# A change to a kernel

A Trainium2 kernel in raw Bass for eight cores. Each change is traced through the code before it is run; then its result is given, and at the end why.

## The inputs

From the reference program:

~~~python
kernel_name = 'mk_seq_postln_d1_jaxref_1024_2b0b7f'
~~~

The reference program's inputs, by name, type and shape, before any split over the cores:

~~~text
L0_attn_x: float32 [4, 4096, 1024]
L0_attn_W_in: float32 [1024, 3072]
L0_attn_b_in: float32 [3072]
L0_attn_k0: float32 [1, 1024, 128]
L0_attn_k1: float32 [1, 1024, 128]
L0_attn_gamma: float32 [1024]
L0_attn_beta: float32 [1024]
L0_attn_W_out: float32 [1024, 1024]
L0_attn_b_out: float32 [1024]
L0_ffn_norm1_w: float32 [1024]
L0_ffn_w1: float32 [4096, 1024]
L0_ffn_act_scale: float32 [1]
L0_ffn_act_bias: float32 [1]
L0_ffn_norm2_w: float32 [4096]
L0_ffn_w2: float32 [1024, 4096]
~~~

## The kernel

This version passes the check below. Parts that the changes do not touch are left out, as marked.

~~~python
import numpy as np
import ml_dtypes
import concourse.bass as bass
import concourse.mybir as mybir
from concourse.bass_utils import run_bass_kernel_spmd
F32 = mybir.dt.float32
BF16 = mybir.dt.bfloat16
F16 = mybir.dt.float16
F8 = mybir.dt.float8e4
OP = mybir.AluOpType
ACT = mybir.ActivationFunctionType
AX = mybir.AxisListType.X
BFnp = ml_dtypes.bfloat16
D = 1024
OPROJ = 3072
HID = 4096
KS = 128
TILE = 128
NHALO = 2
NT = 16
NALL = NHALO + NT
NWELEM = float(HID * D)
LEAD = 8
def _host_consts():
    t = np.arange(256)[:, None]
    f = np.arange(128)[None, :]
    turn = t * (f + 0.5)
    def wrap(p):
        p = np.mod(p, 256.0)
        p = np.where(p >= 128.0, p - 256.0, p)
        return np.where(p == -128.0, 0.0, p)
# ... lines 32 to 36 left out
    def __init__(self, nc):
        self.nc = nc
        self.base = (nc.sbuf_base + 31) // 32 * 32
        self.total = nc.sbuf_top - self.base
        self.cur = 0
    def alloc(self, name, shape, dtype):
        per_part = int(np.prod(shape[1:])) * mybir.dt.size(dtype)
        off = (self.cur + 31) // 32 * 32
        self.cur = off + per_part
        assert self.cur <= self.total, \
            f"SBUF arena overflow at {name}: {self.cur} > {self.total}"
        return self.nc.alloc_sbuf_tensor_at(name, shape, dtype,
                                            offset=self.base + off)
def build_nc():
    nc = bass.Bass("TRN2", target_bir_lowering=False)
    def din(name, shape, dtype=F32):
        return nc.dram_tensor(name, shape, dtype, kind="ExternalInput").ap()
# ... lines 54 to 70 left out
    out_d = nc.dram_tensor("out", [NT * TILE, D], F32, kind="ExternalOutput").ap()
    sc_w2 = nc.dram_tensor("sc_w2", [128, 16 * D], F8, kind="Internal").ap()
    sc_nw2 = nc.dram_tensor("sc_nw2", [1, HID], BF16, kind="Internal").ap()
    sc_xp = nc.dram_tensor("sc_xp", [NT * TILE, D], BF16, kind="Internal").ap()
    ar = Arena(nc)
    A = ar.alloc
# ... lines 77 to 80 left out
    hm_s = A("hm_s", [128, NHALO], F32)
    gamma_s = A("gamma_s", [128, 8], F32)
    beta_s = A("beta_s", [128, 8], F32)
    cc = A("cc", [128, 4], F32)
    asab = A("asab", [128, 2], F32)
    wsum = [A(f"wsum{i}", [128, 32], F32) for i in range(2)]
    wq = [A(f"wq{i}", [128, 4], F32) for i in range(2)]
    ln = {p: A("ln" + p, [128, 5 * NALL], F32) for p in "12"}
    stat = A("stat", [128, 8 * NT], F32)
    ch = A("ch", [128, 8 * 2 * NT], F32)
# ... lines 91 to 97 left out
    o_wg = ar.cur
    Wg = [A(f"Wg{g}", [128, 8 * D], BF16) for g in range(3)]
    o_wo = ar.cur
    Wo = A("Wo", [128, 8 * D], BF16)
# ... lines 102 to 146 left out
    ar.cur = o_xr
    xp_t = [None] + [A(f"xp{i}", [128, D], BF16) for i in (1, 2)]
    out_t = [A(f"outb{i}", [128, D], F32) for i in range(2)]
    t1 = A("t1", [128, D], F32)
    xq1 = A("xq1", [128, D], BF16)
    xp_t[0] = A("xp0", [128, D], BF16)
# ... lines 153 to 161 left out
    def xr_b(j):
        return xr_head[j] if j < 3 else xr_own[(j - 3) % 6]
    def v_b(j):
        return v_head[j] if j < 5 else v_own[(j - 5) % 3]
    def xnT_b(j):
        return xnT_head[j] if j < 5 else xnT_own[(j - 5) % 4]
    from contextlib import ExitStack
    ctx = ExitStack()
    ps = [ctx.enter_context(nc.psum_tensor(f"ps{i}", [128, 1024], F32)) for i in range(4)]
    psT = [p.bitcast(BF16) for p in ps]
    def sem(name):
        return ctx.enter_context(nc.semaphore(name))
    def sems(name, n):
        return [sem(f"{name}{i}") for i in range(n)]
    from concourse.hw_specs import get_activation_tables
    sin_set = exp_set = None
    for _i, _funcs in enumerate(get_activation_tables(nc.m.arch).values()):
        fs = set(_funcs)
        if sin_set is None and ACT.Sin in fs:
            sin_set = _i
        if exp_set is None and {ACT.Identity, ACT.Square, ACT.Relu, ACT.Abs, ACT.Sign,
                                ACT.Ln, ACT.Exp}.issubset(fs):
            exp_set = _i
    MAGIC = 12582912.0
# ... lines 186 to 188 left out
    def half(i, h):
        return ps[i][:, h * 512:(h + 1) * 512]
# ... lines 191 to 193 left out
    gb_in, orow_ld = sem("gb_in"), sem("orow_ld")
    beta_set, beta_mm, wg_set = sem("beta_set"), sem("beta_mm"), sems("wg_set", 3)
    wo_in = sem("wo_in")
    stg_in = sems("stg_in", 5)
# ... lines 198 to 221 left out
    xnh_set, xnTh_set = sem("xnh_set"), sem("xnTh_set")
    sin_done, st1_set, st2_set, job_done, w2a_done = (sem(n) for n in (
        "sin_done", "st1_set", "st2_set", "job_done", "w2a_done"))
    sq1_set, rs1_set, relu_set, relu2_set, sq2_set, rs2_set = (sem(n) for n in (
        "sq1_set", "rs1_set", "relu_set", "relu2_set", "sq2_set", "rs2_set"))
    xnT_set, y2T_set, xq1T_set, xq2T_set = (sem(n) for n in (
        "xnT_set", "y2T_set", "xq1T_set", "xq2T_set"))
    st3_set, on_set = sem("st3_set"), sem("on_set")
    ones_set, xn_set, xg_set, xadd_set, xpo_set, h_set = (sem(n) for n in (
        "ones_set", "xn_set", "xg_set", "xadd_set", "xpo_set", "h_set"))
    rounded, w2_rounded = (sem(n) for n in ("rounded", "w2_rounded"))
    NJ = 112
    def job(k):
        return ("sum", 0, k) if k < 32 else ("sum", 1, k - 32) if k < 64 else \
            ("round", 0, k - 64) if k < 96 else ("keep", 1, k - 80)
    def jobs_of(i):
        return (8 * (i - 3), 8 * (i - 2)) if i < 17 else (NJ, NJ)
    def kept(k):
        return kept_out[k % 2], 16 * ((k - 96) // 2 + 1)
    mean_step = {8: 0, 13: 1}
    def w_piece(w, n):
        if w == 0:
            c, dc = divmod(n, 8)
            return (w1_t[dc * 128:(dc + 1) * 128, c * 1024:(c + 1) * 1024],
                    wq1[:, dc * HID + c * 1024:dc * HID + (c + 1) * 1024])
        return (w2_t[n * 128:(n + 1) * 128, :],
                (wq2a, wq2b)[n // 16][:, (n % 16) * D:(n % 16 + 1) * D])
    def has_v(i):
        return LEAD - 1 <= i and i + 1 < NALL
    ring = [("filt", 0), ("filt", 1), ("t1", 0), ("filt", 2), ("filt", 3), ("t1", 1), ("row", 0),
            ("v", 0), ("t1", 2), ("v", 1), ("t1", 3), ("row", 3), ("v", 2), ("t1", 4), ("v", 3),
            ("t1", 5), ("v", 4), ("t1", 6), ("v", 5), ("t1", 7), ("v", 6), ("row", 1), ("v", 7)]
    for i in range(1, NALL):
        ring += [("f1re", i), ("f1im", i), ("x1", i)]
        ring += [("row", 2)] if i == 2 else []
        ring += [("t2", i - 2)] if i >= 4 else []
        ring += [("v", i + 1)] if has_v(i) else []
        ring += [("i1", i)]
        ring += [("f2re", i - 1), ("f2im", i - 1)] if i >= 3 else []
        ring += [("o", i - 2)] if i >= 4 else []
        ring += [("x2", i - 1)] if i >= 3 else []
        ring += [("mean", mean_step[i])] if i in mean_step else []
        ring += [("t1", i + 2)] if LEAD <= i + 2 < NALL else []
        ring += [("i2", i - 1)] if i >= 3 else []
    ring += [("f2re", 17), ("f2im", 17), ("t3", 0), ("x2", 17), ("t2", 16), ("up", 0), ("i2", 17),
             ("o", 16), ("up", 1), ("t2", 17), ("up", 2), ("t3", 1), ("up", 3), ("o", 17)]
    slot = {use: n % 4 for n, use in enumerate(ring)}
    ring_tail = {slot[use]: use for use in ring[-4:]}
    row_nth = {0: 1, 3: 2, 1: 3, 2: 4}
    def read_out(kind, j):
        return {
            "row": (row_set, row_nth.get(j, 0)), "filt": (k_set, j + 1), "v": (v_raw, j + 1),
            "x1": (x1_set, j), "x2": (x2_set, j - 1),
            "f1re": (re1_set, j), "f1im": (P1_set, 4 * j),
            "f2re": (re2_set, j - 1), "f2im": (P2_set, 4 * j - 4),
            "i1": (y1_set, j), "i2": (y2_set, j - 1), "o": (r_set, j - 1),
            "mean": (scale_set, 3 * j + 1), "up": (relu_set, j + 1),
            "t1": xnT_ready(j), "t2": (y2T_set, j - 1), "t3": (xq1T_set, j + 1),
        }[kind]
    def up_slot(t, c):
        return slot["up", c] if t == 0 else c % 2
    def down_slot(t):
        return 2 if t < NT - 1 else 0
    turns = []
    for _t in range(1, NT):
        turns += [(_t - 1, 0), (_t - 1, 1), (_t - 1, 2), (_t - 1, 3)]
        turns += [(_t + 1, None)] if _t + 1 < NT else []
    turns += [(NT - 1, c) for c in range(4)]
    def turn_half(t, c):
        return psT[3][:, D * (turns.index((t, c)) % 2):D * (turns.index((t, c)) % 2) + D]
    def xn_ready(j):
        return (xnh_set, j + 1) if j < LEAD else (xn_set, j - LEAD + 1)
    def xnT_ready(j):
        return (xnTh_set, j + 1) if j < LEAD else (xnT_set, j - LEAD + 1)
    def xr_landed(j):
        return (xr_in[6 + j], 16) if j < 3 else (xr_in[(j - 3) % 6], 16 * ((j - 3) // 6 + 1))
    def xp_landed(t):
        return xp_in[t % 3], 16 * (t // 3 + 1)
    def lncol(pre, j, k):
        return ln[pre][:, 5 * j + k:5 * j + k + 1]
    def col(buf, n, t, i):
        return buf[:, n * t + i:n * t + i + 1]
    def xsrc(j):
        return x_halo[j * TILE:(j + 1) * TILE, :] if j < NHALO else \
            x_own[(j - NHALO) * TILE:(j - NHALO + 1) * TILE, :]
    def tensor_program(e):
        def pair(kind, j):
            n = ring.index((kind, j))
            if n >= 4:
                e.wait_ge(*read_out(*ring[n - 4]))
            return slot[kind, j]
        def row_beta(g):
            i = pair("row", g)
            if g == 0:
                e.wait_ge(beta_set, 1)
            else:
                e.wait_ge(win_in[g], 128)
            for c in range(8):
                if g == 0:
                    e.wait_ge(wv_in[c], 16)
                for h in range(2):
                    mm = e.matmul(half(i, h), beta_b[:, c * 128:(c + 1) * 128],
                                  Wg[g][:, c * D + h * 512:c * D + (h + 1) * 512],
                                  start=(c == 0), stop=False)
                mm.then_inc(beta_mm, 1)
        def row_bias(g):
            if g == 3:
                i = pair("row", g)
                e.wait_ge(orow_ld, 16)
            else:
                i = slot["row", g]
            if g == 0:
                e.wait_ge(ones_set, 2)
                e.wait_ge(row_ld, 16)
            for h in range(2):
                src = row_in[:, g * D + h * 512:g * D + (h + 1) * 512] if g < 3 else \
                    orow_in[:, h * 512:(h + 1) * 512]
                mm = e.matmul(half(i, h), ones_row[:], src, start=(g == 3), stop=True)
            mm.then_inc(row_mm, 1)
        def filters(k):
            e.wait_ge(kT_in[k], 16)
            e.wait_ge(sin_done, 1)
            for n in range(2):
                i = pair("filt", 2 * k + n)
                for h in range(2):
                    mm = e.matmul(half(i, h), sine[:, n * 128:(n + 1) * 128],
                                  kT[k][:, h * 512:(h + 1) * 512], start=True, stop=True)
                mm.then_inc(filt_mm, 1)
        def project(kind, j, g, done):
            i = pair(kind, j)
            for h in range(2):
                for c in range(8):
                    mm = e.matmul(half(i, h), xnT_b(j)[:, c * 128:(c + 1) * 128],
                                  Wg[g][:, c * D + h * 512:c * D + (h + 1) * 512],
                                  start=(c == 0), stop=(c == 7))
            mm.then_inc(done, 1)
        def turn(half_ps, src, done):
            for c in range(8):
                mm = e.transpose(half_ps[:, c * 128:(c + 1) * 128],
                                 src[:, c * 128:(c + 1) * 128], ident[:])
            mm.then_inc(done, 1)
        def turn_xn(j):
            i = pair("t1", j)
            if j == 0:
                e.wait_ge(ident_in, 16)
            e.wait_ge(*xn_ready(j))
            turn(psT[i][:, 0:D], xn[j % 2], xn_turn)
        def turn_y2(j):
            i = pair("t2", j)
            e.wait_ge(y2_set, j - 1)
            turn(psT[i][:, 0:D], y2, y2_turn)
        def turn_free(t, c):
            n = turns.index((t, c))
            if n < 2:
                e.wait_ge(*read_out(*ring_tail[3]))
            else:
                pt, pc = turns[n - 2]
                e.wait_ge(*((xq1T_set, pt + 1) if pc is None else (xq2T_set, 4 * pt + pc + 1)))
        def turn_xq1(t):
            if t < 2:
                half_ps = psT[pair("t3", t)][:, 0:D]
            else:
                half_ps = turn_half(t, None)
                turn_free(t, None)
            e.wait_ge(xq1_set, t + 1)
            turn(half_ps, xq1, xq1_turn)
        def turn_xq2(t, c):
            turn_free(t, c)
            e.wait_ge(xq2_set, 4 * t + c + 1)
            turn(turn_half(t, c), xq2o[c], xq2_turn)
        def proj_v(j):
            if j == 0:
                e.wait_ge(wg_set[0], 8)
            e.wait_ge(*xnT_ready(j))
            project("v", j, 0, v_mm)
        def proj_x1(j):
            if j == 1:
                e.wait_ge(wg_set[1], 8)
            project("x1", j, 1, x1_mm)
        def proj_x2(j):
            if j == NHALO:
                e.wait_ge(wg_set[2], 8)
            project("x2", j, 2, x2_mm)
        def transform(re, im, j, prev, cur, done):
            for kind, a, b in ((re, "f1a", "f1b"), (im, "f2a", "f2b")):
                i = pair(kind, j)
                for h in range(2):
                    s = slice(h * 512, (h + 1) * 512)
                    e.matmul(half(i, h), wf[a], prev[:, s], start=True, stop=False)
                    mm = e.matmul(half(i, h), wf[b], cur[:, s], start=False, stop=True)
                mm.then_inc(done, 1)
        def forward1(j):
            if j == 1:
                e.wait_ge(trig_set, 2)
                e.wait_ge(v_set, 2)
            else:
                e.wait_ge(v_raw, j + 1)
            transform("f1re", "f1im", j, v_b(j - 1), v_b(j), f1_mm)
        def forward2(j):
            e.wait_ge(y1_set, j)
            transform("f2re", "f2im", j, y1[(j - 1) % 3], y1[j % 3], f2_mm)
        def inverse(kind, j, ready, n, done):
            i = pair(kind, j)
            for k, w in enumerate(("i1", "i2")):
                e.wait_ge(ready, n + k + 1)
                for h in range(2):
                    s = slice(h * 512, (h + 1) * 512)
                    mm = e.matmul(half(i, h), wf[w], Pb[k][:, s], start=(k == 0),
                                  stop=(k == 1), skip_group_check=True)
            mm.then_inc(done, 1)
        def project_out(j):
            i = pair("o", j)
            if j == NHALO:
                e.wait_ge(wo_in, 128)
            e.wait_ge(y2T_set, j - 1)
            for h in range(2):
                for c in range(8):
                    mm = e.matmul(half(i, h), y2T[:, c * 128:(c + 1) * 128],
                                  Wo[:, c * D + h * 512:c * D + (h + 1) * 512],
                                  start=(c == 0), stop=(c == 7))
            mm.then_inc(o_mm, 1)
        def mean(w):
            i = pair("mean", w)
            e.wait_ge(tot_set, w + 1)
            e.matmul(ps[i][:, 0:1], ones_sq[:], wq[w][:, 0:1], start=True,
                     stop=True).then_inc(mean_mm, 1)
# ... lines 448 to 460 left out
                    o = dc * HID + c * 1024 + h * 512
                    mm = e.matmul(half(i, h), xq1T[t % 2][:, dc * 128:(dc + 1) * 128],
                                  wq1[:, o:o + 512], start=(dc == 0), stop=(dc == 7))
            mm.then_inc(up_mm, 1)
        def down(t, c):
            i = down_slot(t)
            if c == 0:
                if t == 0:
                    e.wait_ge(*read_out(*ring_tail[2]))
                elif t < NT - 1:
                    e.wait_ge(add_set, t)
                else:
                    e.wait_ge(relu_set, 4 * t + 3)
            if t == 0 and c < 2:
                e.wait_ge(w2a_done, 8 * (c + 1))
            elif t == 0 and c == 2:
                e.wait_ge(wq2b_in, 32)
            e.wait_ge(xq2T_set, 4 * t + c + 1)
            for h in range(2):
                for q in range(8):
                    n = c * 8 + q
                    o = (n % 16) * D + h * 512
                    mm = e.matmul(half(i, h), xq2T[c][:, q * 128:(q + 1) * 128],
                                  (wq2a, wq2b)[n // 16][:, o:o + 512],
                                  start=(c == 0 and q == 0), stop=(c == 3 and q == 7),
                                  skip_group_check=True)
            mm.then_inc(down_mm, 1)
        filters(0)
        turn_xn(0)
        filters(1)
        turn_xn(1)
        row_beta(0)
        proj_v(0)
        turn_xn(2)
        row_bias(0)
        proj_v(1)
        turn_xn(3)
        row_bias(3)
        proj_v(2)
        turn_xn(4)
        proj_v(3)
        turn_xn(5)
        proj_v(4)
        turn_xn(6)
        proj_v(5)
        turn_xn(7)
        proj_v(6)
        row_beta(1)
        row_bias(1)
        proj_v(7)
        for i in range(1, NALL):
            forward1(i)
            proj_x1(i)
            if i == 2:
                row_beta(2)
                row_bias(2)
            if i >= 4:
                turn_y2(i - 2)
            if has_v(i):
                proj_v(i + 1)
            inverse("i1", i, G1_set, 2 * (i - 1), i1_mm)
            if i >= 3:
                forward2(i - 1)
            if i >= 4:
# ... lines 525 to 527 left out
            if i in mean_step:
                mean(mean_step[i])
            if LEAD <= i + 2 < NALL:
                turn_xn(i + 2)
            if i >= 3:
# ... lines 533 to 572 left out
    def vector_program(e):
        for i, val in enumerate((1e-5, 1e-8, -MAGIC)):
            e.memset(cc[:, i:i + 1], val).then_inc(cc_set, 1)
        def row(g):
            dst, scale = (brow[g], 1.0) if g < 3 else (bo, 0.5)
            e.tensor_scalar(dst[:], ps[slot["row", g]][:], scale, None, OP.mult)._wait_ge(
                row_mm, row_nth[g]).then_inc(row_set, 1)
        def beta_cols():
            e.tensor_scalar(beta_b[:].rearrange("p (c r) -> p c r", c=8),
                            beta_s[:].unsqueeze(2).to_broadcast([128, 8, 128]), 1.0, None,
                            OP.mult)._wait_ge(gb_in, 32).then_inc(beta_set, 1)
        def scale_wv():
            for c in range(8):
                w = Wg[0][:, c * D:(c + 1) * D]
                e.tensor_scalar(w, w, gamma_s[:, c:c + 1], None, OP.mult)._wait_ge(
                    beta_mm, c + 1).then_inc(wg_set[0], 1)
        def tables():
            e.tensor_scalar(trig[:, 0:512], sine[:, 0:512], 1.0, None, OP.mult)._wait_ge(
                sin_done, 1).then_inc(trig_set, 1)
            e.tensor_scalar(trig[:, 512:768], sine[:, 512:768], 1.0 / 128.0, None,
                            OP.mult).then_inc(trig_set, 1)
        def filters(k):
            for n in range(2):
                e.tensor_scalar(Ktab[k][n][:], ps[slot["filt", 2 * k + n]][:], 1.0, None,
                                OP.mult)._wait_ge(filt_mm, 2 * k + n + 1).then_inc(k_set, 1)
        def normalise(j):
            if j >= 2:
                e.wait_ge(xn_turn, j - 1)
            e.tensor_scalar(xn[j % 2][:], xr_b(j)[:], lncol("1", j, 3), lncol("1", j, 4), OP.mult,
                            OP.add)._wait_ge(st1_set, 5 * (j + 1)).then_inc(xnh_set, 1)
        def take_xnT(j):
            e.tensor_scalar(xnT_b(j)[:], psT[slot["t1", j]][:, 0:D], 1.0, None, OP.mult)._wait_ge(
                xn_turn, j + 1).then_inc(xnTh_set, 1)
        def eval_v(j):
            if j >= LEAD:
                e.wait_ge(f1_mm, 2 * (j - 2))
            if j == 0:
                e.wait_ge(row_set, 1)
                e.wait_ge(small_in, 48)
            e.tensor_tensor(v_b(j)[:], ps[slot["v", j]][:], brow[0][:], OP.add)._wait_ge(
                v_mm, j + 1).then_inc(v_raw, 1)
            if j < NHALO:
                e.tensor_scalar(v_b(j)[:], v_b(j)[:], hm_s[:, j:j + 1], None, OP.mult)._wait_ge(
                    v_raw, j + 1).then_inc(v_set, 1)
        def eval_x1(j):
            if j >= 2:
                e.wait_ge(y1_set, j - 1)
            if j == 1:
                e.wait_ge(row_set, 3)
            e.tensor_tensor(x1_b[:], ps[slot["x1", j]][:], brow[1][:], OP.add)._wait_ge(
                x1_mm, j).then_inc(x1_set, 1)
        def eval_x2(j):
            if j >= 3:
                e.wait_ge(y2_set, j - 2)
            else:
                e.wait_ge(row_set, 4)
            e.tensor_tensor(x2_b[:], ps[slot["x2", j]][:], brow[2][:], OP.add)._wait_ge(
                x2_mm, j - 1).then_inc(x2_set, 1)
        def take_y2T(j):
            if j > NHALO:
                e.wait_ge(o_mm, j - 2)
            e.tensor_scalar(y2T[:], psT[slot["t2", j]][:, 0:D], 1.0, None, OP.mult)._wait_ge(
                y2_turn, j - 1).then_inc(y2T_set, 1)
        def products(k, j):
            n, mm, done = ((j, f1_mm, P1_set), (j - 1, f2_mm, P2_set))[k]
            copied, summed = ((re1_set, G1_set), (re2_set, G2_set))[k]
            C, I = Ktab[k]
# ... lines 640 to 648 left out
        def products1(j):
            if j == 1:
                e.wait_ge(k_set, 4)
            elif j < 4:
                e.wait_ge(i1_mm, j - 1)
            else:
                e.wait_ge(i2_mm, j - 3)
            products(0, j)
        def products2(j):
            if j < 17:
                e.wait_ge(i1_mm, j + 1)
            else:
                e.wait_ge(i2_mm, 15)
            products(1, j)
        def gate1(j):
            if j >= 4:
                e.wait_ge(f2_mm, 2 * (j - 3))
            e.wait_ge(x1_set, j)
            e.tensor_tensor(y1[j % 3][:], ps[slot["i1", j]][:], x1_b[:], OP.mult)._wait_ge(
                i1_mm, j).then_inc(y1_set, 1)
        def gate2(j):
            if j > NHALO:
                e.wait_ge(y2_turn, j - 2)
            e.wait_ge(x2_set, j - 1)
            e.tensor_tensor(y2[:], ps[slot["i2", j]][:], x2_b[:], OP.mult)._wait_ge(
                i2_mm, j - 1).then_inc(y2_set, 1)
        def residual(j):
            b = xr_b(j)
            e.wait_ge(xadd_set, j - 1)
            e.scalar_tensor_tensor(b[:], b[:], 2.0, ps[slot["o", j]][:], OP.mult,
                                   OP.add)._wait_ge(o_mm, j - 1).then_inc(r_set, 1)
        def mean_a(w):
            e.reduce_sum(wq[w][:, 0:1], wsum[w][:], axis=AX)._wait_ge(
                job_done, 32 * (w + 1)).then_inc(tot_set, 1)
        def mean_b(w):
            i = slot["mean", w]
            e.tensor_scalar(wq[w][:, 2:3], ps[i][:, 0:1], 1.0 / NWELEM, 1e-5, OP.mult,
                            OP.max)._wait_ge(mean_mm, w + 1).then_inc(scale_set, 1)
            e.reciprocal(wq[w][:, 1:2], wq[w][:, 2:3])._wait_ge(
                scale_set, 3 * w + 1).then_inc(scale_set, 1)
            e.tensor_scalar(wq[w][:, 3:4], wq[w][:, 2:3], -1.0, None,
                            OP.mult).then_inc(scale_set, 1)
        n16 = [0]
        chain_n = [0]
        def round_to(dst, src, m_col, ready, k, qs, ds):
            q = q16[n16[0] % 2]
            n16[0] += 1
            e.tensor_scalar(q[:], src, m_col, 1536.0, OP.mult, OP.add)._wait_ge(
                ready, k).then_inc(qs[0], 1)
            e.tensor_scalar(dst[:], q[:], -1536.0, None, OP.add)._wait_ge(*qs).then_inc(ds, 1)
        def scale_chain(t, pre, amax, w, rs_set, m_set):
            rs, c, ic, m, kk = (col(ch, 8, 2 * t + pre, i) for i in range(1, 6))
            n = chain_n[0]
            chain_n[0] += 3
            e.tensor_scalar(c, amax, rs, 1e-5, OP.mult, OP.max)._wait_ge(
                rs_set, 2 * t + 2).then_inc(chain_set, 1)
            e.reciprocal(ic, c)._wait_ge(chain_set, n + 1).then_inc(chain_set, 1)
            e.tensor_scalar(m, ic, rs, 127.0, OP.mult, OP.mult)._wait_ge(
                chain_set, n + 2).then_inc(chain_set, 1)
            e.tensor_scalar(kk, c, wq[w][:, 2:3], 1.0 / 127.0, OP.mult, OP.mult).then_inc(m_set, 1)
        def quant1(t):
            am = col(stat, 8, t, 1)
            if t == 0:
                e.wait_ge(nw1_in, 16)
                e.wait_ge(xpo_set, 12)
            e.tensor_tensor(t1[:], xp_t[t % 3][:], nw1r[:], OP.mult)._wait_ge(
                *xp_landed(t)).then_inc(t1_set, 1)
            e.reduce_max(am, t1[:], axis=AX, apply_absolute_value=True)._wait_ge(
                t1_set, t + 1).then_inc(am1_set, 1)
            e.wait_ge(am1_set, t + 1)
            scale_chain(t, 0, am, 0, rs1_set, m1_set)
            if t >= 1:
                e.wait_ge(xq1_turn, t)
            round_to(xq1, t1[:], col(ch, 8, 2 * t, 4), chain_set, chain_n[0],
                     (q1_set, t + 1), xq1_set)
        def eval_up(t, c):
            u = 4 * t + c
            if u == 0:
                e.wait_ge(nw2_in, 16)
            e.tensor_tensor(t2f[c][:], t2f[c][:], nw2r[:, c * 1024:(c + 1) * 1024],
                            OP.mult)._wait_ge(sq2_set, u + 1).then_inc(t2_set, 1)
            e.reduce_max(col(am2, 4, t, c), t2f[c][:], axis=AX, apply_absolute_value=True)._wait_ge(
                t2_set, u + 1).then_inc(am2_set, 1)
        def quant2(t):
            ss, am = col(stat, 8, t, 2), col(stat, 8, t, 3)
            e.reduce_sum(ss, ss2[:, 4 * t:4 * t + 4], axis=AX)._wait_ge(
                sq2_set, 4 * t + 4).then_inc(acc_set, 1)
            e.reduce_max(am, am2[:, 4 * t:4 * t + 4], axis=AX)._wait_ge(
                am2_set, 4 * t + 4).then_inc(acc_set, 1)
            e.wait_ge(acc_set, 2 * t + 2)
            scale_chain(t, 1, am, 1, rs2_set, m2_set)
        m_ready = [0]
        def round2(t, c):
            u = 4 * t + c
            if c == 0:
                m_ready[0] = chain_n[0]
            if t >= 1:
                e.wait_ge(xq2_turn, u - 3)
            round_to(xq2o[c], t2f[c][:], col(ch, 8, 2 * t + 1, 4), chain_set, m_ready[0],
                     (q2_set, u + 1), xq2_set)
        def add_stats(t):
            i, o = down_slot(t), out_t[t % 2]
            if t >= 2:
                e.wait_ge(out_done[t % 2], 16 * (t // 2))
            else:
                e.wait_ge(xpo_set, 15 + t)
            e.wait_ge(m2_set, t + 1)
            e.scalar_tensor_tensor(o[:], ps[i][:], col(ch, 8, 2 * t + 1, 5), xp_t[t % 3][:],
                                   OP.mult, OP.add)._wait_ge(down_mm, 4 * t + 4).then_inc(
                add_set, 1)
            bs = bnst[:, 12 * (t % 2):12 * (t % 2) + 12]
            e.wait_ge(add_set, t + 1)
            for h in range(2):
                e.bn_stats(bs[:, h * 6:(h + 1) * 6],
                           o[:, h * 512:(h + 1) * 512]).then_inc(bn_set, 1)
            e.bn_aggr(mv3[:, 8 * t:8 * t + 2], bs)._wait_ge(bn_set, 2 * t + 2).then_inc(mv_set, 1)
            e.tensor_scalar(col(mv3, 8, t, 2), col(mv3, 8, t, 0), -1.0, None, OP.mult)._wait_ge(
                mv_set, 2 * t + 1).then_inc(mv_set, 1)
        normalise(0)
        filters(0)
        take_xnT(0)
        normalise(1)
        beta_cols()
        filters(1)
        take_xnT(1)
        normalise(2)
        scale_wv()
        take_xnT(2)
        normalise(3)
        row(0)
        eval_v(0)
        tables()
        take_xnT(3)
        row(3)
        eval_v(1)
        normalise(4)
        take_xnT(4)
        eval_v(2)
        normalise(5)
        take_xnT(5)
        eval_v(3)
        normalise(6)
        take_xnT(6)
        eval_v(4)
        normalise(7)
        take_xnT(7)
        eval_v(5)
        eval_v(6)
        row(1)
        eval_v(7)
        for i in range(1, NALL):
            products1(i)
            eval_x1(i)
            if i == 2:
                row(2)
            if i >= 4:
                take_y2T(i - 2)
            if has_v(i):
                eval_v(i + 1)
            gate1(i)
            if i >= 3:
                products2(i - 1)
            if i == 17:
                quant1(0)
            if i >= 4:
                residual(i - 2)
# ... lines 815 to 827 left out
        take_y2T(17)
        quant1(1)
        eval_up(0, 0)
        eval_up(0, 1)
# ... lines 832 to 834 left out
        for s in range(1, NT + 2):
# ... lines 836 to 847 left out
            if t + 1 < NT:
                quant1(t + 1)
            if t < NT:
                eval_up(t, 2)
                eval_up(t, 3)
    def scalar_program(e):
        def table(sid):
            e.add_instruction(mybir.InstLoadActFuncSet(
                name=nc.get_next_instruction_name(), act_func_set_id=sid, ins=[], outs=[]))
        def ln_stats(pre, j, n, src, done):
            nmu, sq, lnv, rs, nmr = (lncol(pre, j, k) for k in range(5))
            e.activation(lnj[:], src[:], ACT.Identity, scale=-1.0 / D, accum_out=nmu,
                         saturate=False).then_inc(done, 1)
            e.activation(lnj[:], src[:], ACT.Square, bias=nmu, accum_out=sq,
                         saturate=False)._wait_ge(done, 5 * n + 1).then_inc(done, 1)
            e.activation(lnv, sq, ACT.Ln, scale=1.0 / D, bias=eps5)._wait_ge(
                done, 5 * n + 2).then_inc(done, 1)
            e.activation(rs, lnv, ACT.Exp, scale=-0.5)._wait_ge(done, 5 * n + 3).then_inc(done, 1)
            e.activation(nmr, nmu, ACT.Identity, scale=rs)._wait_ge(
                done, 5 * n + 4).then_inc(done, 1)
        def ln1(j):
            e.wait_ge(*xr_landed(j))
            ln_stats("1", j, j, xr_b(j), st1_set)
        def ln2(j):
            e.wait_ge(r_set, j - 1)
            ln_stats("2", j, j - 2, xr_b(j), st2_set)
        def take_xnT(j):
            if j >= 9:
                e.wait_ge(x2_mm, j - 5)
            e.activation(xnT_b(j)[:], psT[slot["t1", j]][:, 0:D], ACT.Identity)._wait_ge(
                xn_turn, j + 1).then_inc(xnT_set, 1)
        def scale_w(g):
            for c in range(8):
                w = Wg[g][:, c * D:(c + 1) * D]
                e.activation(w, w, ACT.Identity, scale=gamma_s[:, c:c + 1])._wait_ge(
                    beta_mm, 8 * g + c + 1).then_inc(wg_set[g], 1)
        def copy_re1(j):
            if 2 <= j < 4:
                e.wait_ge(i1_mm, j - 1)
            elif j >= 4:
                e.wait_ge(i2_mm, j - 3)
            e.activation(Pb[0][:], ps[slot["f1re", j]][:], ACT.Identity)._wait_ge(
                f1_mm, 2 * j - 1).then_inc(re1_set, 1)
        def copy_re2(j):
            if j < 17:
                e.wait_ge(i1_mm, j + 1)
            else:
                e.wait_ge(i2_mm, 15)
            e.activation(Pb[0][:], ps[slot["f2re", j]][:], ACT.Identity)._wait_ge(
                f2_mm, 2 * j - 3).then_inc(re2_set, 1)
        def take_xq1T(t):
            if t == 0:
                e.wait_ge(xpo_set, 13)
            if t >= 2:
                e.wait_ge(up_mm, 4 * (t - 1))
            src = psT[slot["t3", t]][:, 0:D] if t < 2 else turn_half(t, None)
            e.activation(xq1T[t % 2][:], src, ACT.Identity)._wait_ge(
                xq1_turn, t + 1).then_inc(xq1T_set, 1)
        def take_xq2T(t, c):
            if t >= 1:
                e.wait_ge(down_mm, 4 * (t - 1) + c + 1)
            e.activation(xq2T[c][:], turn_half(t, c), ACT.Identity)._wait_ge(
                xq2_turn, 4 * t + c + 1).then_inc(xq2T_set, 1)
        def work(first, end):
            for k in range(first, end):
                kind, w, n = job(k)
                b = stg[k % 5]
                if kind == "sum":
                    e.activation(b[:], b[:], ACT.Abs, accum_out=wsum[w][:, n:n + 1])._wait_ge(
                        stg_in[k % 5], 16 * (k // 5 + 1)).then_inc(job_done, 1)
                else:
                    if kind == "round" and n == 0:
                        e.wait_ge(x2_mm, 4)
                        e.wait_ge(xpo_set, 1)
                    if k >= 98:
                        e.wait_ge(*kept(k - 2))
                    dst = w_piece(w, n)[1] if kind == "round" else kept_w[k % 2][:]
                    e.activation(dst, b[:], ACT.Sign, bias=nmagic,
                                 saturate=False)._wait_ge(rounded, k - 63).then_inc(job_done, 1)
        def w2_sign(n):
            if n == 0:
                e.wait_ge(v_mm, NALL)
            e.activation(w_piece(1, n)[1], stg[(NJ + n) % 5][:], ACT.Sign, bias=nmagic,
                         saturate=False)._wait_ge(w2_rounded, n + 1).then_inc(w2a_done, 1)
        def quant1(t):
            lnv, rs = (col(ch, 8, 2 * t, i) for i in (0, 1))
            if t == 0:
                e.wait_ge(x1_set, 17)
            else:
                e.wait_ge(sq1_set, t)
            e.activation(xpsq[:], xp_t[t % 3][:], ACT.Square, accum_out=col(stat, 8, t, 0))._wait_ge(
                *xp_landed(t)).then_inc(sq1_set, 1)
            e.activation(lnv, col(stat, 8, t, 0), ACT.Ln, scale=1.0 / D, bias=eps8)._wait_ge(
                sq1_set, t + 1).then_inc(rs1_set, 1)
            e.activation(rs, lnv, ACT.Exp, scale=-0.5)._wait_ge(
                rs1_set, 2 * t + 1).then_inc(rs1_set, 1)
        def relu(t, c):
            u = 4 * t + c
            if c == 0:
                e.wait_ge(m1_set, t + 1)
            if u == 0:
                e.wait_ge(P1_set, 68)
            if u == 1:
                e.wait_ge(P2_set, 64)
            if u >= 2:
                e.wait_ge(h_set, u - 1)
            e.activation(r1s[c % 2][:], ps[up_slot(t, c)][:], ACT.Relu,
                         scale=col(ch, 8, 2 * t, 5))._wait_ge(up_mm, u + 1).then_inc(relu_set, 1)
        def square(t, c):
            u = 4 * t + c
            r = r1s[c % 2]
            e.activation(r[:], r[:], ACT.Square)._wait_ge(relu_set, u + 1).then_inc(relu2_set, 1)
        def power(t, c):
            u = 4 * t + c
            e.wait_ge(*((sq2_set, u) if u else (f1_mm, 34)))
            e.activation(sqj[:], t2f[c][:], ACT.Square, accum_out=col(ss2, 4, t, c))._wait_ge(
                h_set, u + 1).then_inc(sq2_set, 1)
        def quant2(t):
            lnv, rs = (col(ch, 8, 2 * t + 1, i) for i in (0, 1))
            e.activation(lnv, col(stat, 8, t, 2), ACT.Ln, scale=1.0 / HID, bias=eps8)._wait_ge(
                acc_set, 2 * t + 1).then_inc(rs2_set, 1)
            e.activation(rs, lnv, ACT.Exp, scale=-0.5)._wait_ge(
                rs2_set, 2 * t + 1).then_inc(rs2_set, 1)
        def norm(t):
            var, nmu, lnv, rs, nmr = (col(mv3, 8, t, i) for i in range(1, 6))
            o = out_t[t % 2]
            e.activation(lnv, var, ACT.Ln, bias=eps5)._wait_ge(mv_set, 2 * t + 1).then_inc(
                st3_set, 1)
            e.activation(rs, lnv, ACT.Exp, scale=-0.5)._wait_ge(st3_set, 3 * t + 1).then_inc(
                st3_set, 1)
            e.wait_ge(mv_set, 2 * t + 2)
            e.activation(nmr, nmu, ACT.Identity, scale=rs)._wait_ge(st3_set, 3 * t + 2).then_inc(
                st3_set, 1)
            e.activation(o[:], o[:], ACT.Identity, bias=nmr, scale=rs)._wait_ge(
                st3_set, 3 * t + 3).then_inc(on_set, 1)
        e.dma_start(out=ident[:], in_=phase_d[:, 768:896]).then_inc(ident_in, 16)
        e.dma_start(out=gamma_s[:], in_=gamma_t).then_inc(gb_in, 16)
        e.dma_start(out=beta_s[:], in_=beta_t).then_inc(gb_in, 16)
        e.dma_start(out=hm_s[:], in_=hm).then_inc(small_in, 16)
        e.dma_start(out=asab[:, 0:1], in_=as_i[0, :].partition_broadcast(128)).then_inc(small_in, 16)
        e.dma_start(out=asab[:, 1:2], in_=ab_i[0, :].partition_broadcast(128)).then_inc(small_in, 16)
        table(sin_set)
        e.activation(sine[:], phase[:], ACT.Sin, scale=float(np.float32(2.0 * np.pi / 256.0)))._wait_ge(
            phase_in, 16).then_inc(sin_done, 1)
        table(exp_set)
        e.wait_ge(cc_set, 3)
        for j in range(LEAD):
            ln1(j)
        scale_w(1)
        copy_re1(1)
        copy_re1(2)
        scale_w(2)
        for i in range(3, NALL):
            first, end = jobs_of(i)
            copy_re1(i)
            if i >= 5:
                ln2(i - 3)
            if i == 17:
                quant1(0)
            mid = (first + end) // 2
            work(first, mid)
            copy_re2(i - 1)
            if i == 17:
                for n in range(3):
                    w2_sign(n)
            if LEAD <= i + 2 < NALL:
                ln1(i + 2)
            work(mid, end)
            if LEAD <= i + 2 < NALL:
                take_xnT(i + 2)
        copy_re2(17)
        take_xq1T(0)
        ln2(15)
        for n in range(3, 6):
            w2_sign(n)
        ln2(16)
        quant1(1)
        w2_sign(6)
        w2_sign(7)
        relu(0, 0)
        square(0, 0)
        w2_sign(8)
        power(0, 0)
        relu(0, 1)
        square(0, 1)
        w2_sign(9)
        w2_sign(10)
        power(0, 1)
        take_xq1T(1)
        relu(0, 2)
        square(0, 2)
        w2_sign(11)
        w2_sign(12)
        power(0, 2)
        ln2(17)
        relu(0, 3)
        square(0, 3)
        w2_sign(13)
        power(0, 3)
        w2_sign(14)
        w2_sign(15)
        for t in range(1, NT):
            quant2(t - 1)
            relu(t, 0)
            square(t, 0)
            relu(t, 1)
            power(t, 0)
            square(t, 1)
            take_xq2T(t - 1, 0)
            take_xq2T(t - 1, 1)
            power(t, 1)
            relu(t, 2)
            square(t, 2)
            if t >= 2:
                norm(t - 2)
            power(t, 2)
            take_xq2T(t - 1, 2)
            if t + 1 < NT:
                quant1(t + 1)
            relu(t, 3)
            square(t, 3)
            take_xq2T(t - 1, 3)
            if t + 1 < NT:
                take_xq1T(t + 1)
            power(t, 3)
        quant2(NT - 1)
        take_xq2T(NT - 1, 0)
        take_xq2T(NT - 1, 1)
        norm(NT - 2)
        take_xq2T(NT - 1, 2)
        take_xq2T(NT - 1, 3)
        norm(NT - 1)
    def gpsimd_program(e):
        for g in range(3):
            for c in range(8):
                e.dma_start(out=Wg[g][:, c * D:(c + 1) * D],
                            in_=W_in[c * 128:(c + 1) * 128, g * D:(g + 1) * D]).then_inc(
                    wv_in[c] if g == 0 else win_in[g], 16)
            if g == 0:
                e.dma_start(out=row_in[:], in_=b_in).then_inc(row_ld, 16)
                e.dma_start(out=orow_in[:], in_=b_out).then_inc(orow_ld, 16)
                e.memset(ones_row[:], 1.0).then_inc(ones_set, 1)
                e.memset(ones_sq[:], 1.0).then_inc(ones_set, 1)
        def normalise1(j):
            e.wait_ge(xn_turn, j - 1)
            e.tensor_scalar(xn[j % 2][:], xr_b(j)[:], lncol("1", j, 3), lncol("1", j, 4), OP.mult,
                            OP.add)._wait_ge(st1_set, 5 * (j + 1)).then_inc(xn_set, 1)
        def normalise2(j):
            if j > NHALO:
                e.wait_ge(xpo_out, 16 * (j - 2))
            e.tensor_scalar(xpo[:], xr_b(j)[:], lncol("2", j, 3), lncol("2", j, 4), OP.mult,
                            OP.add)._wait_ge(st2_set, 5 * (j - 1)).then_inc(xpo_set, 1)
        def xadd(j):
            if j == NHALO:
                e.wait_ge(row_set, 2)
            b = xr_b(j)
            e.tensor_tensor(b[:], b[:], bo[:], OP.add)._wait_ge(*xn_ready(j)).then_inc(xadd_set, 1)
        def work(first, end):
            for k in range(first, end):
                kind, w, n = job(k)
                b = stg[k % 5]
                if kind != "sum":
                    if n in (0, 16):
                        e.wait_ge(scale_set, 3 * w + 3)
                    e.tensor_scalar(b[:], b[:], wq[w][:, 1:2], MAGIC, OP.mult, OP.add)._wait_ge(
                        stg_in[k % 5], 16 * (k // 5 + 1)).then_inc(rounded, 1)
        def affine(t, c):
            u = 4 * t + c
            if t >= 1:
                e.wait_ge(q2_set, u - 3)
            else:
                e.wait_ge(x2_mm, 16)
            e.tensor_scalar(t2f[c][:], r1s[c % 2][:], asab[:, 0:1], asab[:, 1:2], OP.mult,
                            OP.add)._wait_ge(relu2_set, u + 1).then_inc(h_set, 1)
        def w2_round(n):
            k = NJ + n
            b = stg[k % 5]
            if n == 0:
                e.wait_ge(scale_set, 6)
            e.wait_ge(stg_in[k % 5], 16 * (k // 5 + 1))
            e.tensor_scalar(b[:], b[:], wq[1][:, 1:2], MAGIC, OP.mult, OP.add).then_inc(
                w2_rounded, 1)
        e.dma_start(out=sc_nw2, in_=nw2_r).then_inc(nw2_kept, 16)
        e.wait_ge(filt_mm, 4)
        e.wait_ge(trig_set, 2)
        for c in range(8):
            e.dma_start(out=Wo[:, c * D:(c + 1) * D],
                        in_=W_out[c * 128:(c + 1) * 128, :]).then_inc(wo_in, 16)
        xadd(NHALO)
        for i in range(3, NALL):
            first, end = jobs_of(i)
            mid = (first + end) // 2
            if i == 17:
                e.wait_ge(v_raw, NALL)
                e.dma_start(out=nw1r[:], in_=nw1_r[0, :].partition_broadcast(128)).then_inc(nw1_in, 16)
                for n in range(5):
                    w2_round(n)
            work(first, mid)
            if i >= 5:
                normalise2(i - 3)
            work(mid, end)
            xadd(i)
            if LEAD <= i + 2 < NALL:
                normalise1(i + 2)
        w2_round(5)
        normalise2(15)
        w2_round(6)
        w2_round(7)
        normalise2(16)
        w2_round(8)
        affine(0, 0)
        w2_round(9)
        w2_round(10)
        affine(0, 1)
        w2_round(11)
        w2_round(12)
        affine(0, 2)
        normalise2(17)
        w2_round(13)
        affine(0, 3)
        w2_round(14)
        w2_round(15)
        for t in range(1, NT):
            for c in range(4):
                affine(t, c)
    def sync_program(e):
        def xload(j):
            if j >= 9:
                e.wait_ge(xpo_set, j - 7)
            e.dma_start(out=xr_b(j)[:], in_=xsrc(j)).then_inc(xr_landed(j)[0], 16)
        def xp_store(j):
            e.wait_ge(xpo_set, j - 1)
            e.dma_start(out=sc_xp[(j - NHALO) * TILE:(j - NHALO + 1) * TILE, :],
                        in_=xpo[:]).then_inc(xpo_out, 16)
        def kT_load(k):
            e.dma_start(out=kT[k][:], in_=kT_d[k]).then_inc(kT_in[k], 16)
        def xp_load(t):
            if t == 0:
                e.wait_ge(xpo_set, 12)
            elif t < 3:
                e.wait_ge(xpo_set, 14)
            else:
                e.wait_ge(add_set, t - 2)
            e.wait_ge(xpo_out, 16 * min(t + 1, NT))
            e.dma_start(out=xp_t[t % 3][:],
                        in_=sc_xp[t * TILE:(t + 1) * TILE, :]).then_inc(xp_in[t % 3], 16)
        def load(k):
            w, n = job(k)[1:] if k < NJ else (1, k - NJ)
            e.dma_start(out=stg[k % 5][:], in_=w_piece(w, n)[0]).then_inc(stg_in[k % 5], 16)
        def work(first, end):
            for k in range(first, end):
                e.wait_ge(job_done, k + 1)
                if k >= 96:
                    e.dma_start(out=sc_w2[:, (k - 96) * D:(k - 95) * D],
                                in_=kept_w[k % 2][:]).then_inc(kept_out[k % 2], 16)
                load(k + 5)
        def wq2b_load(h):
            if h == 0:
                e.wait_ge(x1_mm, NALL - 1)
                e.wait_ge(*kept(NJ - 2))
                e.wait_ge(*kept(NJ - 1))
            e.dma_start(out=wq2b[:, 8 * h * D:8 * (h + 1) * D],
                        in_=sc_w2[:, 8 * h * D:8 * (h + 1) * D]).then_inc(wq2b_in, 16)
        def w2_next(first, end):
            for n in range(first, end):
                e.wait_ge(w2a_done, n + 1)
                load(NJ + n + 5)
        def store(t):
            e.wait_ge(on_set, t + 1)
            e.dma_start(out=out_d[t * TILE:(t + 1) * TILE, :], in_=out_t[t % 2][:]).then_inc(
                out_done[t % 2], 16)
# ... lines 1219 to 1224 left out
        for c in range(8):
            e.wait_ge(wv_in[c], 16)
        for j in range(3, 9):
            xload(j)
        e.wait_ge(filt_mm, 4)
        load(0)
        load(1)
        e.wait_ge(row_mm, 4)
        for k in range(2, 5):
            load(k)
        for i in range(3, NALL):
            first, end = jobs_of(i)
            mid = (first + end) // 2
            work(first, mid)
            if 9 <= i + 3 < NALL:
                xload(i + 3)
            if i >= 5:
                xp_store(i - 3)
            if i == 16:
                xp_load(0)
            work(mid, end)
        e.wait_ge(f1_mm, 34)
        e.wait_ge(nw2_kept, 16)
        e.dma_start(out=nw2r[:], in_=sc_nw2[0, :].partition_broadcast(128)).then_inc(nw2_in, 16)
        w2_next(0, 3)
        xp_load(1)
        w2_next(3, 6)
        xp_store(15)
        w2_next(6, 9)
        xp_store(16)
        w2_next(9, 11)
        wq2b_load(0)
        wq2b_load(1)
        xp_store(17)
        for t in range(1, NT):
            if t + 1 < NT:
                xp_load(t + 1)
            if t >= 2:
                store(t - 2)
        store(NT - 2)
        store(NT - 1)
        e.wait_ge(out_done[0], 16 * NT // 2)
        e.wait_ge(out_done[1], 16 * NT // 2)
    with nc.Block() as block:
        @block.sync
        def _(e):
            sync_program(e)
        @block.tensor
        def _(e):
            tensor_program(e)
        @block.vector
        def _(e):
            vector_program(e)
        @block.scalar
        def _(e):
            scalar_program(e)
        @block.gpsimd
        def _(e):
            gpsimd_program(e)
    ctx.close()
    return nc
def kernel(L0_attn_x, L0_attn_W_in, L0_attn_b_in, L0_attn_k0, L0_attn_k1,
           L0_attn_gamma, L0_attn_beta, L0_attn_W_out, L0_attn_b_out,
           L0_ffn_norm1_w, L0_ffn_w1, L0_ffn_act_scale, L0_ffn_act_bias,
           L0_ffn_norm2_w, L0_ffn_w2):
    x = np.ascontiguousarray(np.asarray(L0_attn_x, dtype=np.float32))
    B, T, _ = x.shape
# ... lines 1292 to 1336 left out
~~~

## The check

Each version is built for the chip and then run in the instruction-level simulator with its race detector on. The run must end, and the outputs must be finite and agree with the reference within bounds. A version can fail by a data race, a semaphore race, a deadlock, NaN or inf, wrong values, a read of memory that it has not written, or a refusal by the build. The simulator fills memory that was never written with NaN and refuses most reads of bytes that still belong to an earlier tile.

## Change 1, to the kernel above

~~~diff
--- before.py
+++ after.py
@@ -248,7 +248,7 @@
                 (wq2a, wq2b)[n // 16][:, (n % 16) * D:(n % 16 + 1) * D])
     def has_v(i):
         return LEAD - 1 <= i and i + 1 < NALL
-    ring = [("filt", 0), ("filt", 1), ("t1", 0), ("filt", 2), ("filt", 3), ("t1", 1), ("row", 0),
+    ring = [("filt", 0), ("filt", 1), ("t1", 0), ("t1", 1), ("row", 0), ("filt", 2), ("filt", 3),
             ("v", 0), ("t1", 2), ("v", 1), ("t1", 3), ("row", 3), ("v", 2), ("t1", 4), ("v", 3),
             ("t1", 5), ("v", 4), ("t1", 6), ("v", 5), ("t1", 7), ("v", 6), ("row", 1), ("v", 7)]
     for i in range(1, NALL):
@@ -487,9 +487,9 @@
             mm.then_inc(down_mm, 1)
         filters(0)
         turn_xn(0)
-        filters(1)
         turn_xn(1)
         row_beta(0)
+        filters(1)
         proj_v(0)
         turn_xn(2)
         row_bias(0)
@@ -769,15 +769,15 @@
         take_xnT(0)
         normalise(1)
         beta_cols()
+        take_xnT(1)
+        scale_wv()
+        tables()
+        normalise(2)
         filters(1)
-        take_xnT(1)
-        normalise(2)
-        scale_wv()
         take_xnT(2)
         normalise(3)
         row(0)
         eval_v(0)
-        tables()
         take_xnT(3)
         row(3)
         eval_v(1)
@@ -876,11 +876,11 @@
                 e.wait_ge(x2_mm, j - 5)
             e.activation(xnT_b(j)[:], psT[slot["t1", j]][:, 0:D], ACT.Identity)._wait_ge(
                 xn_turn, j + 1).then_inc(xnT_set, 1)
-        def scale_w(g):
+        def scale_w1():
             for c in range(8):
-                w = Wg[g][:, c * D:(c + 1) * D]
+                w = Wg[1][:, c * D:(c + 1) * D]
                 e.activation(w, w, ACT.Identity, scale=gamma_s[:, c:c + 1])._wait_ge(
-                    beta_mm, 8 * g + c + 1).then_inc(wg_set[g], 1)
+                    beta_mm, c + 9).then_inc(wg_set[1], 1)
         def copy_re1(j):
             if 2 <= j < 4:
                 e.wait_ge(i1_mm, j - 1)
@@ -993,26 +993,27 @@
         e.wait_ge(cc_set, 3)
         for j in range(LEAD):
             ln1(j)
-        scale_w(1)
+        scale_w1()
         copy_re1(1)
         copy_re1(2)
-        scale_w(2)
         for i in range(3, NALL):
             first, end = jobs_of(i)
+            a, b, c = (min(first + m, end) for m in (2, 5, 6))
             copy_re1(i)
-            if i >= 5:
-                ln2(i - 3)
+            work(first, a)
+            if LEAD <= i + 2 < NALL:
+                ln1(i + 2)
             if i == 17:
                 quant1(0)
-            mid = (first + end) // 2
-            work(first, mid)
+            work(a, b)
             copy_re2(i - 1)
             if i == 17:
                 for n in range(3):
                     w2_sign(n)
-            if LEAD <= i + 2 < NALL:
-                ln1(i + 2)
-            work(mid, end)
+            work(b, c)
+            if i >= 5:
+                ln2(i - 3)
+            work(c, end)
             if LEAD <= i + 2 < NALL:
                 take_xnT(i + 2)
         copy_re2(17)
@@ -1020,32 +1021,31 @@
         ln2(15)
         for n in range(3, 6):
             w2_sign(n)
-        ln2(16)
-        quant1(1)
-        w2_sign(6)
-        w2_sign(7)
         relu(0, 0)
         square(0, 0)
-        w2_sign(8)
+        w2_sign(6)
+        quant1(1)
         power(0, 0)
+        w2_sign(7)
         relu(0, 1)
         square(0, 1)
+        w2_sign(8)
+        power(0, 1)
+        take_xq1T(1)
         w2_sign(9)
         w2_sign(10)
-        power(0, 1)
-        take_xq1T(1)
         relu(0, 2)
         square(0, 2)
         w2_sign(11)
+        power(0, 2)
         w2_sign(12)
-        power(0, 2)
-        ln2(17)
         relu(0, 3)
         square(0, 3)
         w2_sign(13)
         power(0, 3)
         w2_sign(14)
         w2_sign(15)
+        ln2(16)
         for t in range(1, NT):
             quant2(t - 1)
             relu(t, 0)
@@ -1056,6 +1056,8 @@
             take_xq2T(t - 1, 0)
             take_xq2T(t - 1, 1)
             power(t, 1)
+            if t == 1:
+                ln2(17)
             relu(t, 2)
             square(t, 2)
             if t >= 2:
@@ -1134,6 +1136,10 @@
             e.dma_start(out=Wo[:, c * D:(c + 1) * D],
                         in_=W_out[c * 128:(c + 1) * 128, :]).then_inc(wo_in, 16)
         xadd(NHALO)
+        for c in range(8):
+            w = Wg[2][:, c * D:(c + 1) * D]
+            e.tensor_scalar(w, w, gamma_s[:, c:c + 1], None, OP.mult)._wait_ge(
+                beta_mm, c + 17).then_inc(wg_set[2], 1)
         for i in range(3, NALL):
             first, end = jobs_of(i)
             mid = (first + end) // 2
@@ -1143,33 +1149,33 @@
                 for n in range(5):
                     w2_round(n)
             work(first, mid)
+            if LEAD <= i + 2 < NALL:
+                normalise1(i + 2)
+            work(mid, end)
+            xadd(i)
             if i >= 5:
                 normalise2(i - 3)
-            work(mid, end)
-            xadd(i)
-            if LEAD <= i + 2 < NALL:
-                normalise1(i + 2)
         w2_round(5)
         normalise2(15)
         w2_round(6)
+        affine(0, 0)
         w2_round(7)
-        normalise2(16)
         w2_round(8)
-        affine(0, 0)
-        w2_round(9)
-        w2_round(10)
         affine(0, 1)
-        w2_round(11)
+        for n in range(9, 12):
+            w2_round(n)
+        affine(0, 2)
         w2_round(12)
-        affine(0, 2)
-        normalise2(17)
         w2_round(13)
         affine(0, 3)
         w2_round(14)
         w2_round(15)
+        normalise2(16)
         for t in range(1, NT):
             for c in range(4):
                 affine(t, c)
+                if (t, c) == (1, 1):
+                    normalise2(17)
     def sync_program(e):
         def xload(j):
             if j >= 9:
@@ -1251,14 +1257,15 @@
         w2_next(3, 6)
         xp_store(15)
         w2_next(6, 9)
-        xp_store(16)
         w2_next(9, 11)
         wq2b_load(0)
         wq2b_load(1)
-        xp_store(17)
+        xp_store(16)
         for t in range(1, NT):
             if t + 1 < NT:
                 xp_load(t + 1)
+            if t == 1:
+                xp_store(17)
             if t >= 2:
                 store(t - 2)
         store(NT - 2)
~~~

### Trace

1. Hunks in order.
 - `ring`: `("t1", 1)` and `("row", 0)` move ahead of `("filt", 2)` and `("filt", 3)`; this changes PSUM slots 0 to 3 and every wait that `pair` derives.
 - Tensor: `filters(1)` moves after `row_beta(0)`.
 - Vector: `take_xnT(1)`, `scale_wv()` and `tables()` move ahead of `normalise(2)` and `filters(1)`.
 - Scalar: `scale_w` becomes `scale_w1`, and the scaling of `Wg[2]` leaves this engine.
 - Scalar loop: `work` is split at 2, 5 and 6; `ln1` moves earlier and `ln2` later.
 - Scalar tail: `quant1(1)`, `ln2(16)`, `ln2(17)` and `w2_sign` are reordered.
 - GpSimd: it gains eight `tensor_scalar` on `Wg[2]`, incrementing `wg_set[2]`; `normalise1`, `normalise2`, `w2_round` and `affine` are reordered.
 - Sync: `xp_store(16)` and `xp_store(17)` move later.

2. Ring slots. The new list starts: 0 filt0, 1 filt1, 2 t1(0), 3 t1(1), 4 row0, 5 filt2, 6 filt3, 7 v0, 8 t1(2), 9 v1, 10 t1(3), 11 row3. With `n % 4` the slots are filt0=0, filt1=1, t1(0)=2, t1(1)=3, row0=0, filt2=1, filt3=2, v0=3, t1(2)=0, v1=1. The first seven entries are permuted only, so every use from index 7 on keeps its slot.

3. Tensor order against ring order. The new program issues filt0, filt1, t1(0), t1(1), row0, filt2, filt3, v0, t1(2), then `row_bias(0)`. The order of uses agrees with the ring. Each `pair` waits on the use four entries earlier:
 - row0 (index 4) waits for filt0: `k_set` >= 1.
 - filt2 (5) waits for filt1: `k_set` >= 2.
 - filt3 (6) waits for t1(0): `xnTh_set` >= 1.
 - v0 (7) waits for t1(1): `xnTh_set` >= 2.
 - t1(2) (8) waits for row0: `read_out("row", 0)` = `(row_set, row_nth[0])` = `row_set` >= 1.

4. Can the first of these be met? On Vector, `normalise(0)`, `filters(0)`, `take_xnT(0)`, `normalise(1)`, `beta_cols()` and `take_xnT(1)` give `k_set` 2, `beta_set` 1 and `xnTh_set` 2. Tensor's `turn_xn(0)` and `turn_xn(1)` need `xnh_set` 1 and 2, from the two normalises. `row_beta(0)` then has `beta_set` and each `wv_in[c]`, and raises `beta_mm` to 8. Vector's `scale_wv()` waits for `beta_mm` 1 to 8 and raises `wg_set[0]` to 8. `tables()` needs only `sin_done`. `normalise(2)` needs `xn_turn` >= 1. Vector's `filters(1)` waits for `filt_mm` 3 and 4, which Tensor's `filters(1)` supplies after `row_beta(0)` with no wait on a later Vector step. No cycle up to here, and `proj_v(0)` proceeds.

5. Does the `turn_xn(2)` wait close? `row_set` is incremented in the printed code by Vector's `row(g)`:
 `e.tensor_scalar(dst[:], ps[slot["row", g]][:], ...)._wait_ge(row_mm, row_nth[g]).then_inc(row_set, 1)`.
 Its first trip is `row(0)`, needing `row_mm` >= 1. `row_mm` is incremented at the end of `row_bias`, and the first call is `row_bias(0)`. The Tensor body reads `proj_v(0)`, `turn_xn(2)`, `row_bias(0)`, `proj_v(1)`. So Tensor sits in `turn_xn(2)` at `e.wait_ge(row_set, 1)`, while the matmul that would lead to that increment comes later in Tensor's own program. The wait heads the program of that engine, and the reorder the Trainium skill grants TensorE is only pulling weight loads ahead; it does not carry `row_bias(0)` past a semaphore wait. This is a cycle.

6. Was it avoided in the old order? There row0 was index 6 and t1(2) index 8, so t1(2) waited on index 4, filt3, with `k_set` >= 4. The first reuse of row0's slot was index 10, t1(3), issued after `row_bias(0)`. So two entries of distance were lost by moving row0 forward, while `row_bias(0)` stayed after `turn_xn(2)`.

7. Is there a second path to `row_set`? On Vector the order is `filters(1)`, `take_xnT(2)`, `normalise(3)`, `row(0)`. `take_xnT(2)` waits for `xn_turn` >= 3, which `turn_xn(2)` produces. Vector also stops before `row(0)`. Thus even with `row_mm` already 1 the two engines would hold one another: t1(2) needs `row(0)`, and `row(0)` follows `take_xnT(2)`. `row(3)`, `row(1)` and `row(2)` are all later on Vector. No printed increment of `row_set` comes before.

8. Does anything fail before that stop? PSUM slots 0 to 3 are reused only after the waits of step 3, and `row_beta(0)` writing slot 0 follows `k_set` 1, Vector's read of filt0. Filt2 and filt3 overwrite slots 1 and 2 after their Vector readers. `xn[0]` is rewritten by `normalise(2)` after `xn_turn` 1. `beta_b` is written before `beta_set`. The in-place scaling of `Wg[0]` chunk c follows `beta_mm` c+1, after its last reader in `row_beta(0)`. Whether `trig`, written earlier by `tables()`, shares bytes with `kT` or another buffer lies in left-out lines, so that place is open.

9. GpSimd's scaling of `Wg[2]`: operands are SBUF, legal for GpSimd. `gamma_s` is covered through `gb_in` 32, `beta_set` and `beta_mm`. The wait `c + 17` is row_beta(2)'s count, as 8 * 2 + c + 1. `proj_x2(2)` waits for `wg_set[2]` 8. Closed, but never reached.

10. Loop moves. `ln1(i + 2)` moves ahead of `ln2(i - 3)`; its load `xload(i + 2)` was issued at trip i-1 and needs `xpo_set` i-5, given by `normalise2(i - 4)` in trip i-1. At trip 9, `xload(11)` was issued in trip 8 and needs 4, from `normalise2(5)`. Closed.

11. Tail. `add_stats(0)` needs `xpo_set` 15, from `normalise2(16)` before GpSimd's t loop; `add_stats(1)` needs 16, from `normalise2(17)` after `affine(1, 1)`. That one needs `xpo_out` 240, from `xp_store(16)` ahead of the Sync loop. Closed on counts; the aliasing of the `xr` area is left out.

12. Weighing. The stop in `turn_xn(2)` holds on every schedule, near the start, and rests on printed lines alone. The only doubt about something earlier is the unseen address of `trig`. The forecast is that the kernel hangs with Tensor waiting for `row_set` 1 and Vector waiting for `xn_turn` 3.

Verdict before the run: it deadlocks (chance of passing: 2 in 100).

### Result

The version deadlocked.

~~~text
DeadlockException: Deadlock detected!
simulate(): machine quiescent with 15 timeline(s) still parked — deadlock:
  Core 0: DVE waits for PE, PE waits for DVE.
  Core 0: DVE is stuck at I-5839 (TensorScalarPtr, kernel.py:604): xn_turn (Sem164) is 2 and must be >= 3. PE I-683 (Matmult, kernel.py:360) would add 1, but comes 9 instructions after I-674, where PE is stuck; 15 m
~~~

## Trying a fix

Steps 5 and 7 found this: DVE at line 604 is take_xnT(2), whose xn_turn stays 2 below 3; PE is parked at I-674, before I-683 of turn_xn(2), consistent with row_set 1. Both row_bias(0) and row(0) must come first; the message is cut.

~~~diff
--- before.py
+++ after.py
@@ -492,6 +492,6 @@
         filters(1)
         proj_v(0)
+        row_bias(0)
         turn_xn(2)
-        row_bias(0)
         proj_v(1)
         turn_xn(3)
@@ -775,7 +775,7 @@
         normalise(2)
         filters(1)
+        row(0)
         take_xnT(2)
         normalise(3)
-        row(0)
         eval_v(0)
         take_xnT(3)
~~~

Tensor's row_bias(0) now raises row_mm with no wait on row_set, Vector's row(0) follows filters(1), and turn_xn(2) finds row_set 1 and xnh_set 3. No count or slot changes. The ring waits for t1(3) and row3 are met by k_set 4 and v_raw 1. The loop and tail moves close on printed counts; the main risk is an alias in left-out lines, above all for the earlier tables() write. Chance of passing: 86 in 100.

The patched version passed the check.

The run confirms that the two moves together end the deadlock and that no later fault shows in the simulator; it was not run on a chip. The patch cures the fault and keeps the new ring. It adds no order that the new ring does not already ask for: `turn_xn(2)` waits for `row_set` 1, which needs `row_bias(0)` and `row(0)`, and `take_xnT(2)`, with `normalise(3)` behind it, needs `turn_xn(2)`. Neither move was run alone. The aliasing that the forecast feared stays unseen.

## Why change 1 failed

The rule comes from `pair`: a ring use waits for `read_out(*ring[n - 4])`, so the work that feeds this read must be issued, on each engine involved, before that engine can block on the waiter. Before the change, `("t1", 2)` waited for filt3, `k_set` 4, which Vector's `filters(1)` gives ahead of `take_xnT(2)`.

A chip would hang as well: the waits are in the program, and the Trainium skill's page on debugging hangs names an unsatisfiable set of semaphore waits as a cause.

The trace in hindsight. Step 5 decided it, deriving the wait from steps 2 and 3. Step 7 completed it, and shows why both engines' orders had to change.

Step 1 overstates one point: the new `ring` does not change every wait that `pair` derives. From index 11, `("row", 3)`, on, each use waits for the same entry as before, since only the first seven entries are permuted. Steps 5 and 7 do not rest on that clause.

Step 8 left the address of `trig` open and step 11 the `xr` aliasing, both on left-out lines. The patched version keeps the moved `tables()` and the later normalise and store calls, so the simulator found no fault in either; that settles nothing about a chip.

To carry over. When uses in a slot ring are permuted, recompute which use each later entry waits for, and check on every engine that the awaited read, and the work feeding it, is issued before that engine can block on the waiter.
